# Pacing of the indirect gather DMAs issued from GpSimd in the sparse expert path

A Trainium2 kernel in raw Bass, reviewed for correctness before it was run.

## The reference

~~~python
import numpy as np
import jax
import jax.numpy as jnp
def _softmax(x, axis=-1):
    return jax.nn.softmax(x, axis=axis)
def _gelu(x):
    return jax.nn.gelu(x, approximate=True)
def _silu(x):
    return jax.nn.silu(x)
def _sigmoid(x):
    return jax.nn.sigmoid(x)
def _layernorm(x, axis=-1, eps=1e-05):
    m = jnp.mean(x, axis=axis, keepdims=True)
    v = jnp.var(x, axis=axis, keepdims=True)
    return (x - m) / jnp.sqrt(v + eps)
def _scatter_add(tgt, idx, src, axis=0):
    return tgt.at[idx].add(src)
def _segment_sum(src, seg, n):
    return jax.ops.segment_sum(src, seg, n)
kernel_name = 'mk_hybrid_d1_jaxref_r8_64bb93'
def setup_inputs(seed: int=0):
    np.random.seed(seed)
    _w = jnp.asarray
    def _L0_attn_a_setup():
        import jax, jax.numpy as jnp
        import numpy as np
        HIDDEN = 128
        NHEADS = 16
        HEAD_DIM = HIDDEN // NHEADS
        CONV_K = 4
        EPS = 1e-06
        def _short_conv(x, w):
            K = w.shape[-1]
            L = x.shape[1]
            xp = jnp.pad(x, ((0, 0), (K - 1, 0), (0, 0)))
            y = jnp.zeros_like(x)
            for k in range(K):
                y = y + xp[:, k:k + L, :] * w[:, k]
            return y
        def _l2norm(x):
            n = jnp.sqrt(jnp.sum(x * x, axis=-1, keepdims=True))
            return x / jnp.maximum(n, EPS)
        def _delta_rule(q, k, v, beta):
            b, h, l, dk = q.shape
            dv = v.shape[-1]
            q = q * dk ** (-0.5)
            S0 = jnp.zeros((b, h, dk, dv), dtype=v.dtype)
            def step(S, inp):
                q_t, k_t, v_t, b_t = inp
                v_new = (v_t - jnp.einsum('bhd,bhdm->bhm', k_t, S)) * b_t[..., None]
                S = S + jnp.einsum('bhd,bhm->bhdm', k_t, v_new)
                o_t = jnp.einsum('bhd,bhdm->bhm', q_t, S)
                return (S, o_t)
            ql, kl, vl = (t.transpose(2, 0, 1, 3) for t in (q, k, v))
            bl = beta.transpose(2, 0, 1)
            S, o = jax.lax.scan(step, S0, (ql, kl, vl, bl))
            return (o.transpose(1, 2, 0, 3), S)
        def _reference_tuple_inner(x, Wq, Wk, Wv, Wb, Wo, conv_q, conv_k, conv_v, o_norm_w):
            b, l, _ = x.shape
            q = x @ Wq.T
            k = x @ Wk.T
            v = x @ Wv.T
            beta = jax.nn.sigmoid(x @ Wb.T)
            q = jax.nn.silu(_short_conv(q, conv_q))
            k = jax.nn.silu(_short_conv(k, conv_k))
            v = jax.nn.silu(_short_conv(v, conv_v))
            def to_heads(t):
                return t.reshape(b, l, NHEADS, HEAD_DIM).transpose(0, 2, 1, 3)
            q, k, v = (to_heads(q), to_heads(k), to_heads(v))
            beta = beta.transpose(0, 2, 1)
            q = _l2norm(q)
            k = _l2norm(k)
            o, S = _delta_rule(q, k, v, beta)
            o = o * jax.lax.rsqrt(jnp.mean(o * o, axis=-1, keepdims=True) + EPS) * o_norm_w
            out = o.transpose(0, 2, 1, 3).reshape(b, l, HIDDEN) @ Wo.T
            return (out, S)
        key = jax.random.key(seed)
        ks = jax.random.split(key, 10)
        b, l = (4, 128)
        init = 0.02
        return {'x': jax.random.normal(ks[0], (b, l, HIDDEN), dtype=jnp.float32), 'Wq': jax.random.normal(ks[1], (HIDDEN, HIDDEN), dtype=jnp.float32) * init, 'Wk': jax.random.normal(ks[2], (HIDDEN, HIDDEN), dtype=jnp.float32) * init, 'Wv': jax.random.normal(ks[3], (HIDDEN, HIDDEN), dtype=jnp.float32) * init, 'Wb': jax.random.normal(ks[4], (NHEADS, HIDDEN), dtype=jnp.float32) * init, 'Wo': jax.random.normal(ks[5], (HIDDEN, HIDDEN), dtype=jnp.float32) * init, 'conv_q': jax.random.normal(ks[6], (HIDDEN, CONV_K), dtype=jnp.float32) * 0.3, 'conv_k': jax.random.normal(ks[7], (HIDDEN, CONV_K), dtype=jnp.float32) * 0.3, 'conv_v': jax.random.normal(ks[8], (HIDDEN, CONV_K), dtype=jnp.float32) * 0.3, 'o_norm_w': jnp.ones((HEAD_DIM,), dtype=jnp.float32)}
    _L0_attn_a_in = _L0_attn_a_setup()
    def _L0_attn_b_setup():
        import jax, jax.numpy as jnp
        import numpy as np
        NUM_HEADS = 16
        EPS = 1e-05
        CHUNK = 128
        def _linear_attention(x, Wq, Wk, Wv, Wo, bo):
            B, T, E = x.shape
            H = NUM_HEADS
            d = E // H
            def proj(W):
                return (x @ W.T).reshape(B, T, H, d).transpose(0, 2, 1, 3)
            phi_q = jax.nn.elu(proj(Wq)) + 1.0
            phi_k = jax.nn.elu(proj(Wk)) + 1.0
            V = proj(Wv)
            nC = T // CHUNK
            def to_chunks(a):
                return a.reshape(B, H, nC, CHUNK, d).transpose(2, 0, 1, 3, 4)
            qc, kc, vc = (to_chunks(phi_q), to_chunks(phi_k), to_chunks(V))
            mask = jnp.tril(jnp.ones((CHUNK, CHUNK), x.dtype))
            S0 = jnp.zeros((B, H, d, d), x.dtype)
            z0 = jnp.zeros((B, H, d), x.dtype)
            def step(carry, inp):
                S, z = carry
                q, k, v = inp
                A = jnp.einsum('bhid,bhjd->bhij', q, k) * mask
                num = jnp.einsum('bhij,bhjd->bhid', A, v) + jnp.einsum('bhid,bhde->bhie', q, S)
                den = jnp.sum(A, axis=-1) + jnp.einsum('bhid,bhd->bhi', q, z) + EPS
                out = num / den[..., None]
                S = S + jnp.einsum('bhjd,bhje->bhde', k, v)
                z = z + jnp.sum(k, axis=2)
                return ((S, z), out)
            _, outs = jax.lax.scan(step, (S0, z0), (qc, kc, vc))
            out = outs.transpose(1, 2, 0, 3, 4).reshape(B, H, T, d)
            out = out.transpose(0, 2, 1, 3).reshape(B, T, E)
            return out @ Wo.T + bo
        key = jax.random.key(seed)
        ks = jax.random.split(key, 6)
        B, T, E = (2, 256, 128)
        s = 1.0 / np.sqrt(E)
        return {'x': jax.random.normal(ks[0], (B, T, E), jnp.float32), 'Wq': jax.random.normal(ks[1], (E, E), jnp.float32) * s, 'Wk': jax.random.normal(ks[2], (E, E), jnp.float32) * s, 'Wv': jax.random.normal(ks[3], (E, E), jnp.float32) * s, 'Wo': jax.random.normal(ks[4], (E, E), jnp.float32) * s, 'bo': jnp.zeros((E,), jnp.float32)}
    _L0_attn_b_in = _L0_attn_b_setup()
    def _L0_ffn_setup():
        import jax, jax.numpy as jnp
        import numpy as np
        TOP_K = 2
        key = jax.random.key(seed)
        k1, k2, k3, k4 = jax.random.split(key, 4)
        B, T, D, F, E = (2, 128, 128, 256, 8)
        x = jax.random.normal(k1, (B, T, D), dtype=jnp.float32)
        Wg = jax.random.normal(k2, (D, E), dtype=jnp.float32) * 0.02
        W1 = jax.random.normal(k3, (E, D, F), dtype=jnp.float32) * 0.02
        W2 = jax.random.normal(k4, (E, F, D), dtype=jnp.float32) * 0.02
        return {'x': x, 'Wg': Wg, 'W1': W1, 'W2': W2}
    _L0_ffn_in = _L0_ffn_setup()
    _d = {'L0_attn_a_x': _L0_attn_a_in['x'], 'L0_attn_a_Wq': _L0_attn_a_in['Wq'], 'L0_attn_a_Wk': _L0_attn_a_in['Wk'], 'L0_attn_a_Wv': _L0_attn_a_in['Wv'], 'L0_attn_a_Wb': _L0_attn_a_in['Wb'], 'L0_attn_a_Wo': _L0_attn_a_in['Wo'], 'L0_attn_a_conv_q': _L0_attn_a_in['conv_q'], 'L0_attn_a_conv_k': _L0_attn_a_in['conv_k'], 'L0_attn_a_conv_v': _L0_attn_a_in['conv_v'], 'L0_attn_a_o_norm_w': _L0_attn_a_in['o_norm_w'], 'L0_attn_b_Wq': _L0_attn_b_in['Wq'], 'L0_attn_b_Wk': _L0_attn_b_in['Wk'], 'L0_attn_b_Wv': _L0_attn_b_in['Wv'], 'L0_attn_b_Wo': _L0_attn_b_in['Wo'], 'L0_attn_b_bo': _L0_attn_b_in['bo'], 'L0_ffn_Wg': _L0_ffn_in['Wg'], 'L0_ffn_W1': _L0_ffn_in['W1'], 'L0_ffn_W2': _L0_ffn_in['W2']}
    _x0 = _d['L0_attn_a_x']
    _d['L0_attn_a_x'] = jax.random.normal(jax.random.fold_in(jax.random.key(seed), 1), (8, 512, 128), dtype=_x0.dtype)
    del _x0
    return _d
def reference(L0_attn_a_x, L0_attn_a_Wq, L0_attn_a_Wk, L0_attn_a_Wv, L0_attn_a_Wb, L0_attn_a_Wo, L0_attn_a_conv_q, L0_attn_a_conv_k, L0_attn_a_conv_v, L0_attn_a_o_norm_w, L0_attn_b_Wq, L0_attn_b_Wk, L0_attn_b_Wv, L0_attn_b_Wo, L0_attn_b_bo, L0_ffn_Wg, L0_ffn_W1, L0_ffn_W2):
    def _L0_attn_a_ref(x, Wq, Wk, Wv, Wb, Wo, conv_q, conv_k, conv_v, o_norm_w):
        import jax, jax.numpy as jnp
        import numpy as np
        HIDDEN = 128
        NHEADS = 16
        HEAD_DIM = HIDDEN // NHEADS
        CONV_K = 4
        EPS = 1e-06
        def _short_conv(x, w):
            K = w.shape[-1]
            L = x.shape[1]
            xp = jnp.pad(x, ((0, 0), (K - 1, 0), (0, 0)))
            y = jnp.zeros_like(x)
            for k in range(K):
                y = y + xp[:, k:k + L, :] * w[:, k]
            return y
        def _l2norm(x):
            n = jnp.sqrt(jnp.sum(x * x, axis=-1, keepdims=True))
            return x / jnp.maximum(n, EPS)
        def _delta_rule(q, k, v, beta):
            b, h, l, dk = q.shape
            dv = v.shape[-1]
            q = q * dk ** (-0.5)
            S0 = jnp.zeros((b, h, dk, dv), dtype=v.dtype)
            def step(S, inp):
                q_t, k_t, v_t, b_t = inp
                v_new = (v_t - jnp.einsum('bhd,bhdm->bhm', k_t, S)) * b_t[..., None]
                S = S + jnp.einsum('bhd,bhm->bhdm', k_t, v_new)
                o_t = jnp.einsum('bhd,bhdm->bhm', q_t, S)
                return (S, o_t)
            ql, kl, vl = (t.transpose(2, 0, 1, 3) for t in (q, k, v))
            bl = beta.transpose(2, 0, 1)
            S, o = jax.lax.scan(step, S0, (ql, kl, vl, bl))
            return (o.transpose(1, 2, 0, 3), S)
        def _reference_tuple_inner(x, Wq, Wk, Wv, Wb, Wo, conv_q, conv_k, conv_v, o_norm_w):
            b, l, _ = x.shape
            q = x @ Wq.T
            k = x @ Wk.T
            v = x @ Wv.T
            beta = jax.nn.sigmoid(x @ Wb.T)
            q = jax.nn.silu(_short_conv(q, conv_q))
            k = jax.nn.silu(_short_conv(k, conv_k))
            v = jax.nn.silu(_short_conv(v, conv_v))
            def to_heads(t):
                return t.reshape(b, l, NHEADS, HEAD_DIM).transpose(0, 2, 1, 3)
            q, k, v = (to_heads(q), to_heads(k), to_heads(v))
            beta = beta.transpose(0, 2, 1)
            q = _l2norm(q)
            k = _l2norm(k)
            o, S = _delta_rule(q, k, v, beta)
            o = o * jax.lax.rsqrt(jnp.mean(o * o, axis=-1, keepdims=True) + EPS) * o_norm_w
            out = o.transpose(0, 2, 1, 3).reshape(b, l, HIDDEN) @ Wo.T
            return (out, S)
        return _reference_tuple_inner(x, Wq, Wk, Wv, Wb, Wo, conv_q, conv_k, conv_v, o_norm_w)[0]
    def _L0_attn_b_ref(x, Wq, Wk, Wv, Wo, bo):
        import jax, jax.numpy as jnp
        import numpy as np
        NUM_HEADS = 16
        EPS = 1e-05
        CHUNK = 128
        def _linear_attention(x, Wq, Wk, Wv, Wo, bo):
            B, T, E = x.shape
            H = NUM_HEADS
            d = E // H
            def proj(W):
                return (x @ W.T).reshape(B, T, H, d).transpose(0, 2, 1, 3)
            phi_q = jax.nn.elu(proj(Wq)) + 1.0
            phi_k = jax.nn.elu(proj(Wk)) + 1.0
            V = proj(Wv)
            nC = T // CHUNK
            def to_chunks(a):
                return a.reshape(B, H, nC, CHUNK, d).transpose(2, 0, 1, 3, 4)
            qc, kc, vc = (to_chunks(phi_q), to_chunks(phi_k), to_chunks(V))
            mask = jnp.tril(jnp.ones((CHUNK, CHUNK), x.dtype))
            S0 = jnp.zeros((B, H, d, d), x.dtype)
            z0 = jnp.zeros((B, H, d), x.dtype)
            def step(carry, inp):
                S, z = carry
                q, k, v = inp
                A = jnp.einsum('bhid,bhjd->bhij', q, k) * mask
                num = jnp.einsum('bhij,bhjd->bhid', A, v) + jnp.einsum('bhid,bhde->bhie', q, S)
                den = jnp.sum(A, axis=-1) + jnp.einsum('bhid,bhd->bhi', q, z) + EPS
                out = num / den[..., None]
                S = S + jnp.einsum('bhjd,bhje->bhde', k, v)
                z = z + jnp.sum(k, axis=2)
                return ((S, z), out)
            _, outs = jax.lax.scan(step, (S0, z0), (qc, kc, vc))
            out = outs.transpose(1, 2, 0, 3, 4).reshape(B, H, T, d)
            out = out.transpose(0, 2, 1, 3).reshape(B, T, E)
            return out @ Wo.T + bo
        return _linear_attention(x, Wq, Wk, Wv, Wo, bo)
    def _L0_ffn_ref(x, Wg, W1, W2):
        import jax, jax.numpy as jnp
        import numpy as np
        TOP_K = 2
        B, T, D = x.shape
        E = Wg.shape[-1]
        xt = x.reshape(B * T, D)
        logits = xt @ Wg
        probs = jax.nn.softmax(logits, axis=-1)
        topw, topi = jax.lax.top_k(probs, TOP_K)
        topw = topw / jnp.sum(topw, axis=-1, keepdims=True)
        combine = jnp.sum(jax.nn.one_hot(topi, E, dtype=xt.dtype) * topw[..., None], axis=1)
        h = jax.nn.relu(jnp.einsum('nd,edf->enf', xt, W1))
        y = jnp.einsum('enf,efd->end', h, W2)
        out = jnp.einsum('ne,end->nd', combine, y)
        return out.reshape(B, T, D)
    x = L0_attn_a_x
    x = x + _L0_attn_a_ref(_layernorm(x, axis=-1), L0_attn_a_Wq, L0_attn_a_Wk, L0_attn_a_Wv, L0_attn_a_Wb, L0_attn_a_Wo, L0_attn_a_conv_q, L0_attn_a_conv_k, L0_attn_a_conv_v, L0_attn_a_o_norm_w)
    x = x + _L0_ffn_ref(_layernorm(x, axis=-1), L0_ffn_Wg, L0_ffn_W1, L0_ffn_W2)
    x = x + _L0_attn_b_ref(_layernorm(x, axis=-1), L0_attn_b_Wq, L0_attn_b_Wk, L0_attn_b_Wv, L0_attn_b_Wo, L0_attn_b_bo)
    x = x + _L0_ffn_ref(_layernorm(x, axis=-1), L0_ffn_Wg, L0_ffn_W1, L0_ffn_W2)
    return x
_drawn_inputs = setup_inputs
def setup_inputs(seed=0):
    import zlib
    import numpy as np
    out = dict(_drawn_inputs(seed))
    spreads = {'L0_attn_a_o_norm_w': (1.0, 0.2), 'L0_attn_b_bo': (0.0, 0.1)}
    factors = {'L0_attn_b_Wq': 2.769}
    for name, (base, spread) in spreads.items():
        noise = np.random.default_rng([zlib.crc32(name.encode()), seed]).standard_normal(out[name].shape)
        drawn = base * np.exp(spread * noise) if base else spread * noise
        out[name] = jnp.asarray(drawn.astype(out[name].dtype))
    for name, factor in factors.items():
        out[name] = (out[name] * factor).astype(out[name].dtype)
    return out
~~~

## The kernel before

This version passed the check below.

Parts that the change does not touch are left out, as marked.

~~~python
from contextlib import ExitStack
import concourse.bass as bass
from concourse import mybir
F32 = mybir.dt.float32
F32R = mybir.dt.float32r
I32 = mybir.dt.int32
ALU = mybir.AluOpType
ACT = mybir.ActivationFunctionType
AX_X = mybir.AxisListType.X
B, L, D = 8, 512, 128
H, HD = 16, 8
KC = 4
E, FF = 8, 256
EV = E // 2
CH = 64
NCH = L // CH
NT = B * CH
J = NT // 128
BS = 4
NB = CH // BS
O_GROUPS = ((0, 6), (6, 12), (12, NB))
PAIRS = BS * (BS - 1) // 2
FC = FF // 128
HV = HD + 1
NP = H // 2
HALF_STATE = HD * HV
GROUPS = ((6,), (7, 8), (9, 10), (11, 12), (13, 14))
SPARSE = [r for group in GROUPS for r in group]
DENSE = [r for r in range(2 * NCH) if r not in SPARSE]
GROUP_OF = {r: g for g, group in enumerate(GROUPS) for r in group}
TILE = 128
ROOM = [NT * len(group) + TILE for group in GROUPS]
TILES = [2 * NT * len(group) // TILE + E - 1 for group in GROUPS]
MOST_TILES = max(TILES)
PAIRS_AT = [(g, first, min(2, TILES[g] - first)) for g in range(len(GROUPS)) for first in range(0, TILES[g], 2)]
MIXES = E + 1
WARM = (4, 14, 6, 3, 3, 3, 3)
LN_EPS, DELTA_EPS, LIN_EPS = 1e-5, 1e-6, 1e-5
QSCALE = float(HD) ** -0.5
# ... lines 40 to 50 left out
def build(nc, d, out):
    with ExitStack() as ctx:
        def sb(name, shape, dtype=F32):
            return ctx.enter_context(nc.sbuf_tensor(name, shape, dtype))
        def sem(name):
            return ctx.enter_context(nc.semaphore(name))
# ... lines 57 to 183 left out
        lower = sb("lower", [128, E, E])
        row_at = sb("row_at", [128, len(SPARSE), 2, J], I32)
        back_at = sb("back_at", [128, len(SPARSE), 2, J], I32)
        gate_of = sb("gate_of", [128, len(SPARSE), 2, J])
        total = sb("total", [1, 1])
        SLOTS = max(map(len, GROUPS))
# ... lines 190 to 195 left out
        mask = left_mem[:, 0:SLOTS * J * E].rearrange("p (c j e) -> p c j e", c=SLOTS, j=J)
        ahead = left_mem[:, 96:96 + SLOTS * (J + 1) * E].rearrange("p (c j e) -> p c j e", c=SLOTS, j=J + 1)
        sel_row = left_mem[:, 224:288].rearrange("p (s j e) -> p s j e", s=2, j=J)
        sel_gate = left_mem[:, 288:352].rearrange("p (s j e) -> p s j e", s=2, j=J)
        row_sum = left_mem[:, 352:352 + SLOTS * 2 * J].rearrange("p (c s j) -> p c s j", c=SLOTS, s=2)
        gate_part = left_mem[:, 376:384].rearrange("p (s j) -> p s j", s=2)
        STEPS = max(ROOM) // TILE
# ... lines 203 to 217 left out
        BUFFERS = 6
        ROWS_WHY = "a tile starts inside its expert's room, and a pad starts at an expert's count, which is less than the room by a tile"
        EXPERT_WHY = "a tile's expert is the number of experts, of seven, whose tiles start at or below it"
# ... lines 221 to 234 left out
        bank = ctx.enter_context(nc.psum_tensor("bank", [128, 8, 512], F32))
        TB, QB, KB, MB, XB, ZB, YB = 0, 1, 2, 3, 4, 5, 7
# ... lines 237 to 239 left out
        def y_bank(e, wide):
            return YB if wide and e % 2 else XB
        s_qkv = nc.dram_tensor("s_qkv", [NCH, 3, B, D, CH], F32, kind="Internal").ap()
        s_beta = nc.dram_tensor("s_beta", [NCH, B, H, CH], F32, kind="Internal").ap()
        s_o = nc.dram_tensor("s_o", [B, H, HD, CH], F32, kind="Internal").ap()
        s_x = nc.dram_tensor("s_x", [NCH, 128, J * D], F32, kind="Internal").ap()
        s_xs = [nc.dram_tensor(f"s_xs{g}", [E * ROOM[g], D], F32, kind="Internal").ap() for g in range(len(GROUPS))]
        s_ys = [nc.dram_tensor(f"s_ys{g}", [TILE * TILES[g], D], F32, kind="Internal").ap()
# ... lines 248 to 296 left out
        scattered = [sem(f"scattered_{k}") for k in range(2)]
        gathered = [sem(f"gathered_{k}") for k in range(2)]
        rows_loaded = [sem(f"rows_loaded_{k}") for k in range(BUFFERS)]
        weights_loaded = [sem(f"weights_loaded_{k}") for k in range(BUFFERS)]
# ... lines 301 to 303 left out
        TAPS = [slice(KC, 2 * KC), slice(2 * KC, 3 * KC + 1), slice(0, KC)]
        FIRST_SILU = {(0, 0): 1, (0, 1): 2, (0, 2): 3, (1, 0): 4, (1, 1): 5, (1, 2): 6}
        FIRST_QK = {(0, "k"): 1, (0, "q"): 2, (1, "k"): 3, (1, "q"): 4}
        FIRST_PROJECTED = {(0, "k"): 1, (0, "v"): 2, (0, "beta"): 3, (0, "q"): 4, (1, "k"): 6, (1, "v"): 7, (1, "beta"): 5, (1, "q"): 8}
        FIRST_BANKS = [dict(k=KB, v=ZB, beta=XB, q=QB), dict(k=MB, v=ZB + 1, beta=XB, q=ZB)]
        WEIGHTS = [(w1, d["w1"]), (wo_a[:], d["wo_a"]), (onorm[:], d["onorm"]), (wg[:], d["wg"]),
# ... lines 310 to 312 left out
        POOL_ALL = 11
        HALF = CH // 2
        FIRST = [i * (BS - 1) - i * (i - 1) // 2 for i in range(BS)]
        LATER = [[(a, max(i + 1, 2 * a)) for a in range(BS // 2) if 2 * a + 1 > i] for i in range(BS - 1)]
        PRE_OPS = 2 + (BS - 1) + 2 * (BS - 1)
        GROUP_OPS = BS + 4
        NG = len(O_GROUPS)
        ROUTE_OPS = 10
        CONSTS, SELECT_OPS, TABLE_OPS = 5 + 2 * len(GROUPS), 8, 20
        PAIRS_OF = len(PAIRS_AT)
# ... lines 323 to 331 left out
        def same_parity(r):
            return len([k for k in SPARSE if k < r and k % 2 == r % 2])
        def scaled_even(n):
            return EV * (n - NCH + 2)
        block = ctx.enter_context(nc.Block())
        @block.sync
        def _(sp):
# ... lines 339 to 544 left out
            def store_sparse(r):
                sp.wait_ge(combined, 2 * (SPARSE.index(r) + 1))
                at = rows_at[r].rearrange("p j d -> p (j d)") if r >= NCH - 1 else x_r[:].rearrange("p j d -> p (j d)")
                if r < NCH:
# ... lines 549 to 687 left out
            sp.wait_ge(last_stored, 2 * 16 * (len(DENSE) - N1))
            sp.wait_ge(out_stored, 16 * len([r for r in SPARSE if r >= NCH]))
        @block.gpsimd
        def _(pool):
# ... lines 692 to 717 left out
            nc.gpsimd.affine_select(before[:], every[:], [[1, 128]], ALU.is_ge, 0.0, -1, -1).then_inc(pool_ready, 1)
            keys, values = wv[:, 0:HD], wv[:, HD:2 * HD]
            by_step = wv[:].rearrange("p f (a n j) -> p f a j n", a=BS // 2, j=2)
            k_step = pin[:, 0].rearrange("p d (a n j) -> p d a j n", a=BS // 2, j=2)
            q_step = q_p[:].rearrange("p d (a n j) -> p d a j n", a=BS // 2, j=2)
            turned = q_t[:].rearrange("p (a n j) d -> p n a j d", a=BS // 2, j=2)
            def delta_keys(c):
                base = PRE_OPS * c
                pool.wait_ge(k_loaded, 16 * (c + 1))
                pool.wait_ge(beta_loaded, 16 * (c + 1))
                if due(c):
                    pool.wait_ge(staged, 6 * c)
                tt(keys, pin[:, 0], bc(beta_p[:], 1, HD), ALU.mult).then_inc(pre, 1)
                pool.wait_ge(pre, base + 1)
                for i in range(BS - 1):
                    for a, j in LATER[i]:
                        to = FIRST[i] + j - i - 1
                        last = tt(kk[:, :, to:to + 2 * a + 2 - j], by_step[:, 0:HD, a, j - 2 * a:],
                                  bc(k_step[:, :, i // 2, i % 2], 2, 2 * a + 2 - j), ALU.mult)
                    last.then_inc(pre, 1)
                pool.wait_ge(v_loaded, 16 * (c + 1))
                tt(values, pin[:, 1], bc(beta_p[:], 1, HD), ALU.mult).then_inc(pre, 1)
            def delta_solve(c):
                base = PRE_OPS * c + 2 + BS - 1
                pool.wait_ge(kdot_ready, c + 1)
                for i in range(BS - 1):
                    part = wv_part[:, :, 0:BS - 1 - i]
                    pool.wait_ge(pre, base + 2 * i)
                    tt(part, bc(by_step[:, :, i // 2, i % 2], 2, BS - 1 - i), bc(kdot[:, FIRST[i]:FIRST[i + 1]], 1, 2 * HD), ALU.mult
                       ).then_inc(pre, 1)
                    pool.wait_ge(pre, base + 2 * i + 1)
                    for a, j in LATER[i]:
                        steps = by_step[:, :, a, j - 2 * a:]
                        last = tt(steps, steps, wv_part[:, :, j - i - 1:2 * a + 1 - i], ALU.subtract)
                    last.then_inc(pre, 1)
            def delta_queries(c):
                pool.wait_ge(q_loaded, 16 * (c + 1))
                pool.wait_ge(k_loaded, 16 * (c + 1))
                if due(c):
                    pool.wait_ge(qdot_ready, 2 * c)
                tt(qk[:, :, 0], q_step[:, :, 0, 0], k_step[:, :, 0, 0], ALU.mult)
                tt(qk[:, :, 1:3], bc(q_step[:, :, 0, 1], 2, 2), k_step[:, :, 1], ALU.mult).then_inc(qk_products, 1)
                tt(qk[:, :, 3], q_step[:, :, 1, 0], k_step[:, :, 1, 1], ALU.mult).then_inc(qk_products, 1)
            def delta_outputs(c, g):
                first, end = O_GROUPS[g]
                n, at = slice(first, end), GROUP_OPS * (NG * c + g)
                oq = oq_mem[:, oq_size * (g % 2):oq_size * (g % 2) + (end - first) * BS * HD * (HD + 1)].rearrange(
                    "p (n j m d) -> p n j m d", j=BS, m=HD, d=HD + 1)
                later = later_u[:, :, 0:end - first]
                last_use = NG * c + (0, -1, 1)[g]
                if due(last_use):
                    pool.wait_ge(o_summed, last_use)
                pool.wait_ge(qdot_ready, 2 * (c + 1))
                pool.wait_ge(q_turned, c + 1)
                pool.wait_ge(step, 4 * (NB * c + end))
                if due(at):
                    pool.wait_ge(o_part, at)
                tt(later, u[:, n, :, 2:4].rearrange("p n m i -> p i n m"), bc(qdot[:, 1:3, n], 3, HD), ALU.mult).then_inc(o_part, 1)
                for j in range(BS):
                    s_at = hist[:, first + (j > 0):end + (j > 0), :, :, BS]
                    tt(oq[:, :, j, :, 0:HD], s_at, bc(turned[:, n, j // 2, j % 2], 2, HD), ALU.mult
                       ).then_inc(o_part, 1)
                tt(oq[:, :, 0::2, :, HD].rearrange("p n j m -> p j n m"), u[:, n, :, 0::3].rearrange("p n m j -> p j n m"),
                   bc(qdot[:, 0::3, n], 3, HD), ALU.mult).then_inc(o_part, 1)
                pool.wait_ge(o_part, at + 1)
                tt(oq[:, :, 1, :, HD], later[:, 0], later[:, 1], ALU.add).then_inc(o_part, 1)
                pool.wait_ge(o_part, at + 1 + BS)
                rows = oq.rearrange("p n j m d -> p (n j m) d")
                tt(rows[:, :, HD // 2:HD], rows[:, :, 0:HD // 2], rows[:, :, HD // 2:HD], ALU.add).then_inc(o_part, 1)
            def moe_add(n, e):
                pool.wait_ge(odd_scaled, EV * n + e // 2 + 1)
                if e > 3:
                    pool.wait_ge(odd_added, EV * n + e // 2 - 1)
                tt(x_odd[:], x_odd[:], y_odd[:], ALU.add).then_inc(odd_added, 1)
            def moe_finish(n, even=x2):
                moe_add(n, E - 1)
                pool.wait_ge(odd_added, EV * n + EV - 1)
                pool.wait_ge(added, EV * (n + 1))
                tt(x_odd[:], x_odd[:], even[:], ALU.add).then_inc(odd_added, 1)
            def moe_split(n):
                pool.wait_ge(xT_ready, n + 1)
                tt(xT_l[:], xfT[:], xT_h[:].bitcast(F32), ALU.subtract).then_inc(xT_rest, 1)
            def step1(i, ahead=True, out=True, moe=True):
                n = i - 2
                if ahead:
                    delta_keys(i + 1)
                    delta_solve(i + 1)
                delta_outputs(i, 0)
                if ahead:
                    delta_queries(i + 1)
                if moe:
                    moe_add(n, 3)
                delta_outputs(i, 1)
                if moe:
                    moe_add(n, 5)
                if out and ahead:
                    moe_split(i - 1)
                delta_outputs(i, 2)
                if moe:
                    moe_finish(n, y_even)
            def columns_cleared():
                pool.wait_ge(w1_split, 2)
                for g in range(2):
                    column = oq_mem[:, oq_size * g:oq_size * (g + 1)].rearrange("p (n j m d) -> p n j m d", j=BS, m=HD, d=HD + 1)
                    nc.gpsimd.memset(column[:, :, BS - 1, :, HD], 0.0).then_inc(oq_cleared, 1)
            delta_queries(0)
            delta_keys(1)
            delta_solve(1)
            delta_outputs(0, 0)
            columns_cleared()
            delta_queries(1)
            delta_outputs(0, 1)
            delta_outputs(0, 2)
            step1(1, moe=False)
            with pool.Fori(2, NCH - 1) as i:
                step1(i)
            step1(NCH - 1, ahead=False)
            def lin_keep(c):
                pool.wait_ge(xb_loaded, 16 * (c + 2))
                if c:
                    pool.wait_ge(x3_ready, c)
                tt(x_keep[:], x_b[:], bc(bo_rows[:], 1, J), ALU.add).then_inc(kept, 1)
            def scatter(r):
                k, g = SPARSE.index(r), GROUP_OF[r]
                pool.wait_ge(rows_ready, k + 1)
                pool.wait_ge(xf_ready, J * (r + 1))
                pool.wait_ge(o_part, NG * GROUP_OPS * NCH)
                for s in range(2):
                    for j in range(J):
                        nc.gpsimd.indirect_dma_start(
                            s_xs[g], bass.IndirectOffsetOnAxis(ap=row_at[:, k, s, j:j + 1], axis=0),
                            xf_at[r % 2][:, j], None).then_inc(scattered[r % 2], 16)
            def gather(r):
                k, g = SPARSE.index(r), GROUP_OF[r]
                last = max(p for p in range(PAIRS_OF) if PAIRS_AT[p][0] == g)
                for b in range(len(ys)):
                    pool.wait_ge(tile_stored[b], 16 * len([p for p in range(last + 1) if p % len(ys) == b]))
                pool.wait_ge(tabled, TABLE_OPS * (g + 1))
                if k >= 2:
                    pool.wait_ge(combined, 2 * (k - 1))
                for s in range(2):
                    for j in range(J):
                        nc.gpsimd.indirect_dma_start(
                            gathered_at[k % 2][:, s, j], None, s_ys[g],
                            bass.IndirectOffsetOnAxis(ap=back_at[:, k, s, j:j + 1], axis=0)).then_inc(gathered[k % 2], 16)
            lin_keep(0)
            scatter(6)
            lin_keep(1)
            scatter(7)
            scatter(8)
            lin_keep(2)
            scatter(9)
            lin_keep(3)
            gather(6)
            scatter(10)
            lin_keep(4)
            gather(7)
            scatter(11)
            lin_keep(5)
            gather(8)
            scatter(12)
            lin_keep(6)
            scatter(13)
            gather(9)
            scatter(14)
            lin_keep(7)
            gather(10)
            gather(11)
            gather(12)
            gather(13)
            gather(14)
        @block.scalar
        def _(act):
            def norm_centre(src, dst, neg_mean, c, mean_ready, centred):
                for j in range(J):
                    nc.scalar.activation(dst[:, j], src[:, j], ACT.Copy, scale=-1.0 / D, accum_out=neg_mean[:, j:j + 1]
                                         ).then_inc(mean_ready, 1)
                for j in range(J):
                    act.wait_ge(mean_ready, J * c + j + 1)
                    nc.scalar.activation(dst[:, j], src[:, j], ACT.Identity, bias=neg_mean[:, j:j + 1]).then_inc(centred, 1)
            def norm_rstd(dst, square_sum, rstd, own, c, centred, squared, log, ready, apart=squares):
                for j in range(J):
                    act.wait_ge(centred, J * own + j + 1)
                    nc.scalar.activation(apart[:, j], dst[:, j], ACT.Square, accum_out=square_sum[:, j:j + 1]
                                         ).then_inc(squared, 1)
                act.wait_ge(squared, J * (own + 1))
                nc.scalar.activation(rstd[:], square_sum[:], ACT.Ln, bias=eps_ln[:], scale=1.0 / D).then_inc(log, 1)
                act.wait_ge(log, c + 1)
                nc.scalar.activation(rstd[:], rstd[:], ACT.Exp, scale=-0.5).then_inc(ready, 1)
            def norm_scale(dst, rstd, c, ready, done):
                act.wait_ge(ready, c + 1)
                for j in range(J):
                    nc.scalar.activation(dst[:, j], dst[:, j], ACT.Copy, scale=rstd[:, j:j + 1]).then_inc(done, 1)
            def xn_centre(c):
                act.wait_ge(x_loaded, 16 * c)
                act.wait_ge(xn_transposed, c)
                norm_centre(x_in, xn, neg_mean, c - 2, mean_ready, xn_centred)
            def xn_rstd(c):
                norm_rstd(xn, square_sum, rstd, c - 2, c, xn_centred, xn_squared, rstd_log, rstd_ready)
            def xn_scale(c):
                norm_scale(xn, rstd, c, rstd_ready, xn_ready)
            def prep_xn(c):
                xn_centre(c)
                xn_rstd(c)
                xn_scale(c)
            def first_lin_centre():
                act.wait_ge(xb_loaded, 16 * 2)
                act.wait_ge(xn_transposed, NCH)
                norm_centre(x_b, xn, neg_mean, NCH - 2, mean_ready, xn_centred)
            def first_lin_rstd():
                norm_rstd(xn, square_sum, rstd, NCH - 2, NCH, xn_centred, xn_squared, rstd_log, rstd_ready)
            def first_lin_scale():
                norm_scale(xn, rstd, NCH, rstd_ready, xn_ready)
            def lin_rstd(c):
                act.wait_ge(mv_ready, J * (c + 2))
                nc.scalar.activation(rstd[:], mv[:, :, 1], ACT.Ln, bias=eps_ln[:]).then_inc(rstd_log, 1)
                act.wait_ge(rstd_log, NCH + c + 1)
                nc.scalar.activation(rstd[:], rstd[:], ACT.Exp, scale=-0.5).then_inc(rstd_ready, 1)
            def delta_turn(c):
                act.wait_ge(q_loaded, 16 * (c + 1))
                if due(c):
                    act.wait_ge(o_part, NG * GROUP_OPS * c)
                nc.scalar.copy(q_t[:].rearrange("p t d -> p d t"), q_p[:]).then_inc(q_turned, 1)
            def delta_stage(c, late):
                if late:
                    if due(c):
                        act.wait_ge(step, 4 * NB * c - 1)
                else:
                    act.wait_ge(pre, PRE_OPS * (c + 1))
                    act.wait_ge(taps_low, len(TAPS))
                    if due(c):
                        act.wait_ge(step, 4 * (NB * c - NB // 2) - 1)
                n = slice(NB // 2 * late, NB // 2 * late + NB // 2)
                steps = wv[:].rearrange("p f (a n j) -> p a n f j", a=BS // 2, j=2)
                for a in range(BS // 2):
                    last = nc.scalar.activation(nw[late][:, :, a], steps[:, a, n, 0:HD], ACT.Copy, scale=-1.0)
                last.then_inc(staged, 1)
                for a in range(BS // 2):
                    last = nc.scalar.copy(k_now[late].rearrange("p d (n a j) -> p a d n j", a=BS // 2, j=2)[:, a],
                                          pin[:, 0].rearrange("p d (a n j) -> p a d n j", a=BS // 2, j=2)[:, a, :, n])
                last.then_inc(staged, 1)
                for a in range(BS // 2):
                    last = nc.scalar.copy(prod[:, n, a, :, HD], steps[:, a, n, HD:2 * HD])
                last.then_inc(staged, 1)
            def prep_xnT(c, first=False, tb=KB):
                act.wait_ge(xn_transposed, c + 1)
                if due(4 * c):
                    act.wait_ge(projected, 4 * c)
                if not first:
                    for x in (xnT_h, xnT_l):
                        nc.scalar.copy(x[:, :, 0:KC - 1], x[:, :, CH:CH + KC - 1]).then_inc(halo_kept, 1)
                    act.wait_ge(halo_kept, 2 * c)
                nc.scalar.copy(xnT_h[:, :, KC - 1:], bank[:, tb, :].rearrange("p (b t) -> p b t", b=B)
                               ).then_inc(xnT_ready, 1)
            def timed(x, a):
                return x.rearrange("p (b n a j) -> p a (b n) j", b=B, a=BS // 2, j=2)[:, a].rearrange("p (b n) j -> p b n j", b=B)
            def paired(x, a):
                return x.rearrange("p (b a n j) -> p a b n j", b=B, a=BS // 2, j=2)[:, a]
            def prep_silu(c, z):
                act.wait_ge(projected, 4 * c + z + 1)
                if due(16 * c):
                    act.wait_ge((q_stored, k_stored, v_stored)[z], 16 * c)
                for a in range(BS // 2):
                    last = nc.scalar.activation(paired(qkv[:, z], a), timed(bank[:, (QB, KB, QB)[z], :], a), ACT.Silu)
                last.then_inc(silu_ready, 1)
            def prep_beta(c):
                act.wait_ge(projected, 4 * c + 4)
                if due(16 * c):
                    act.wait_ge(beta_stored, 16 * c)
                for a in range(BS // 2):
                    last = nc.scalar.activation(paired(beta_T[:], a), timed(bank[0:H, KB, :], a), ACT.Exp, scale=-1.0)
                last.then_inc(beta_exp, 1)
                act.wait_ge(beta_exp, c + 1)
                nc.scalar.activation(beta_T[:], beta_T[:], ACT.Ln, bias=one_col[0:H]).then_inc(beta_log, 1)
                act.wait_ge(beta_log, c + 1)
                nc.scalar.activation(beta_T[:], beta_T[:], ACT.Exp, scale=-1.0).then_inc(beta_ready, 1)
            def prep_square(c):
                act.wait_ge(silu_ready, 3 * c + 2)
                nc.scalar.activation(sq, qkv[:, 0:2], ACT.Square).then_inc(squared, 1)
            def prep_norm(c):
                act.wait_ge(norms, c + 1)
                nc.scalar.activation(rqk[:], bank[:, QB:QB + 2, :], ACT.Relu, bias=neg_l2[:]).then_inc(norm_max, 1)
                act.wait_ge(norm_max, c + 1)
# ... lines 1001 to 1077 left out
            def lin_xT(c):
# ... lines 1079 to 1081 left out
                nc.scalar.copy(xbT, bank[:, YB if c else KB, :]).then_inc(xnT_ready, 1)
            def step1(i, prep=True, out=True, moe=True, tail=True, ahead=True, far=True, dense=True, staging=True):
                c, o, n = i + 2, i - 1, i - 2
                if moe:
                    moe_expert(n, 0)
                if staging:
                    delta_stage(i, True)
                if moe and tail:
                    moe_scale(n - 1, 7, wide=False)
                if moe:
# ... lines 1092 to 1128 left out
                if not dense:
                    first_lin_centre()
                if ahead:
                    delta_stage(i + 1, False)
                if out:
# ... lines 1134 to 1138 left out
                if prep:
                    prep_beta(c)
                if out and dense:
                    moe_split(o)
                if not dense:
# ... lines 1144 to 1294 left out
            step1(NCH - 2, prep=False, far=False)
            step1(NCH - 1, prep=False, ahead=False, far=False, dense=False)
            moe_scale(5, 7, wide=False)
            lin_xT(0)
# ... lines 1299 to 1573 left out
        def _(pe):
            def normed_of(c):
                return max(FIRST_QK[0, "k"], FIRST_QK[0, "q"]) if isinstance(c, int) and c == 2 else 2 * c
            def prep_transpose(c, tb=KB):
                pe.wait_ge(xn_ready, J * (c + 1))
# ... lines 1579 to 1612 left out
            def out_norms(c):
                pe.wait_ge(o_squared, c + 1)
                if due(c):
                    pe.wait_ge(routed, c)
                    pe.wait_ge(lsub_ready, c)
                    pe.wait_ge(gate_ready, c)
                if isinstance(c, int) and c > SPARSE[0]:
                    routed_away(c)
                nc.tensor.matmul(bank[:, MB, :], ones_block[:], osq[:], start=True, stop=True).then_inc(o_norms, 1)
# ... lines 1622 to 1627 left out
            def moe_transpose(n):
                pe.wait_ge(xf_ready, J * (n + 1))
                for j in range(J):
                    last = nc.tensor.transpose(bank[:, MB, 128 * j:128 * j + 128], (xf_at[n % 2] if isinstance(n, int) and n >= SPARSE[0] else xf)[:, j], ident[:])
                last.then_inc(xf_transposed, 1)
            def moe_route(n):
# ... lines 1634 to 1651 left out
            def moe_down(n, e, wide=True, first=False):
                pe.wait_ge(hid_ready, FC * (E * n + e + 1))
                if e % 2 == 0 and wide and not first:
                    pe.wait_ge(even_scaled, scaled_even(n) + e // 2)
                elif e % 2 == 0:
# ... lines 1657 to 1670 left out
            def moe_expert(n, e, wide=True, first=False):
                moe_up(n, e)
                if e >= 1:
                    moe_down(n, e - 1, wide, first and e <= 2)
            def lin_turn(c):
                pe.wait_ge(xn_ready, J * (NCH + c + 1))
# ... lines 1677 to 1739 left out
            def first_project(c, name):
# ... lines 1741 to 1743 left out
                if c == 0:
                    pe.wait_ge(taps_low, dict(k=1, beta=2, v=2, q=3)[name])
                if c and name == "beta":
                    pe.wait_ge(beta_exp, c)
                if c and name == "q":
                    pe.wait_ge(silu_ready, FIRST_SILU[0, 1])
                terms = [(3 * KC, slice(KC - 1, KC - 1 + CH))] if name == "beta" else [
# ... lines 1751 to 1826 left out
            def routed_away(n):
                pe.wait_ge(gate_ready, n)
                pe.wait_ge(rows_ready, len([r for r in SPARSE if r < n]))
                full = len([group for group in GROUPS if group[-1] < n])
                if full:
                    pe.wait_ge(tabled, TABLE_OPS * (full - 1) + 2)
            def lin_numer(c, j):
                pe.wait_ge(att_ready, J * c + j + 1)
                if j == 0:
                    pe.wait_ge(v_ready, 2 * (c + 1))
                    pe.wait_ge(ktok_ready, 2 * min(c + 1, NCH - 1))
                    if c:
                        pe.wait_ge(state_ready, 2 * c)
                if j == 1 and c:
                    routed_away(NCH + c)
                elif j == 1:
# ... lines 1843 to 1846 left out
                for n in range(NP):
                    for p in range(2):
                        last = nc.tensor.matmul(o[p][:, 2 * HV * n:2 * HV * n + 2 * HV], att[:, j % 2, n // 4, p, n % 4],
                                                v_bd[:, 2 * j + p, n].rearrange("p r e -> p (r e)"), start=(n == 0),
                                                stop=(c == 0 and n == NP - 1), skip_group_check=True)
                if c:
                    for p in range(2):
# ... lines 1854 to 1883 left out
            def place(r):
                k, g = SPARSE.index(r), GROUP_OF[r]
                pe.wait_ge(selected, SELECT_OPS * (k + 1))
                pe.wait_ge(pool_ready, POOL_ALL + CONSTS)
# ... lines 1888 to 1890 left out
                for h in halves:
                    last = nc.tensor.matmul(place_at[h], every[:, h], ahead[:, slot(r), 0:J], start=False, stop=True,
                                            skip_group_check=True)
                if r == GROUPS[g][-1]:
                    for h in halves:
                        last = nc.tensor.matmul(count_at[h], every[:, h], ahead[:, slot(r), J], start=True, stop=True,
                                                skip_group_check=True)
                last.then_inc(positioned, 1)
# ... lines 1899 to 1944 left out
            def dense_down(n, e):
                pe.wait_ge(hid_ready, FC * (E * n + e + 1))
                if n == N1 and e == 1:
                    pe.wait_ge(odd_scaled, EV * n)
                if e > 1 or n > N1:
# ... lines 1950 to 2311 left out
        def _(dve):
# ... lines 2313 to 2340 left out
            def delta_products(c, n, first=False):
                for g, (begin, _) in enumerate(O_GROUPS):
                    if g and n == begin - 1 and not first:
                        dve.wait_ge(o_part, GROUP_OPS * (NG * (c - 1) + g + 1))
                if n:
# ... lines 2346 to 2455 left out
            def moe_mix(n, e):
# ... lines 2457 to 2459 left out
                else:
                    dve.wait_ge(gate_taken, n + 1)
                if e == E - 2 and due(EV * n):
                    dve.wait_ge(odd_added, EV * n)
                for j in range(J):
# ... lines 2465 to 2474 left out
            def dense_mix(n, e):
# ... lines 2476 to 2483 left out
                for j in range(J):
                    last = stt(x2[:, j], bank[:, y_bank(e, True), 128 * j:128 * j + 128], gate_now[:, j, e:e + 1],
                               x2[:, j] if e else rows_at[dense_route(n)][:, j], ALU.mult, ALU.add)
                    if e == E - 1 and j == J // 2 - 1:
                        last.then_inc(mixed, 1)
                last.then_inc(mixed, 1)
# ... lines 2490 to 2551 left out
            dve.wait_ge(pool_ready, POOL_ALL)
            def between(i, blk, gap, prep, out, moe, ahead, dense):
                c, o, n = i + 2, i - 1, i - 2
                at = (blk, gap)
# ... lines 2556 to 2567 left out
                elif at == (4, 0):
                    if ahead:
                        delta_kdot(i + 1)
                elif at == (6, 1):
# ... lines 2572 to 2596 left out
                elif at == (15, 0):
                    if moe:
                        moe_mix(n, 6)
                    if out and dense:
                        moe_pick(o, close=True)
                elif at == (15, 1):
                    if out and dense:
                        moe_pick_sum(o, close=True)
                elif at == (15, 3):
                    if out and dense:
                        moe_pick_inverse(o)
                    delta_sum(i, 0)
                    if out and dense:
                        moe_weights(o, close=True)
                    if prep:
                        prep_qk(c)
            def between_first(blk, gap):
# ... lines 2614 to 2618 left out
                elif at == (15, 3):
                    delta_sum(0, 0)
                    prep_qk(2)
            def step1(i, prep=True, out=True, moe=True, ahead=True, first=False, dense=True):
                def gap(blk, at):
                    if first:
                        between_first(blk, at)
                    else:
                        between(i, blk, at, prep, out, moe, ahead, dense)
                delta_take(i, first)
                for blk in range(NB):
# ... lines 2630 to 2665 left out
            step1(NCH - 2, prep=False)
            step1(NCH - 1, prep=False, ahead=False, dense=False)
            def lin_pre(c):
                dve.wait_ge(xb_loaded, 16 * (c + 2))
# ... lines 2670 to 2697 left out
            def lin_out(c, j):
                dve.wait_ge(numer, J * c + j + 1)
                if c and j == 0:
                    dve.wait_ge(lin_transposed, c)
                src = bank[:, numer_bank(c, j), 0:H * HV].rearrange("p (h e) -> p h e", h=H)
# ... lines 2703 to 2730 left out
            def select(n):
                k, ranks = SPARSE.index(n), routing(True)[0]
                done = SELECT_OPS * k
                dve.wait_ge(route, ROUTE_OPS * n + 8)
# ... lines 2735 to 2737 left out
                ts(mask[:, slot(n)], ranks, 1.5, None, ALU.is_lt).then_inc(selected, 1)
                nc.vector.tensor_copy(ahead[:, slot(n), 0], ahead[:, slot(n) - 1, J] if slot(n) else expert_part[:, GROUP_OF[n]]
                                      ).then_inc(selected, 1)
                dve.wait_ge(selected, done + 2)
                stt(sel[:, slot(n), 1], ranks, 1.5, sel[:, slot(n), 0], ALU.is_lt, ALU.subtract).then_inc(selected, 1)
                for j in range(J):
                    dve.wait_ge(selected, done + (3 if j == 0 else 4 + j))
                    tt(ahead[:, slot(n), j + 1], ahead[:, slot(n), j], mask[:, slot(n), j], ALU.add).then_inc(selected, 1)
            def rows(n):
                k = SPARSE.index(n)
                dve.wait_ge(positioned, k + 1)
                dve.wait_ge(selected, SELECT_OPS * k + 4)
# ... lines 2750 to 2754 left out
            def gates(n):
                k = SPARSE.index(n)
                dve.wait_ge(positioned, k + 1)
                moe_pick(n, close=True)
# ... lines 2759 to 2767 left out
            def table(g):
# ... lines 2769 to 2771 left out
                counts, number = low["counts"], tile_number[one, 0:many]
                dve.wait_ge(positioned, SPARSE.index(GROUPS[g][-1]) + 1)
                tt(counts, count_at, expert_at[:, g], ALU.subtract).then_inc(tabled, 1)
                nc.vector.tensor_copy(pad_at[:, g], count_at[one]).then_inc(tabled, 1)
# ... lines 2776 to 2801 left out
            def back(g):
                k, count = SPARSE.index(GROUPS[g][0]), len(GROUPS[g])
                rows_of = slice(0, 2 * J * count)
                dve.wait_ge(tabled, TABLE_OPS * g + 17)
# ... lines 2806 to 2813 left out
            def combine(n):
                k, x = SPARSE.index(n), rows_at[n]
                dve.wait_ge(gathered[k % 2], 16 * 2 * J * (k // 2 + 1))
                for s in range(2):
                    if s:
# ... lines 2819 to 3017 left out
def kernel(**inputs):
# ... lines 3019 to 3029 left out
    arrays = {
# ... lines 3031 to 3035 left out
        "onorm": np.tile(a("attn_a_o_norm_w"), H)[:, None],
# ... lines 3037 to 3052 left out
    d = {k: nc.dram_tensor("in_" + k, v.shape, mybir.dt.from_np(v.dtype), kind="ExternalInput").ap()
         for k, v in arrays.items()}
    out = nc.dram_tensor("out_x", (NCH, 128, J * D), F32, kind="ExternalOutput").ap()
# ... lines 3056 to 3060 left out
~~~

## The change

The eight indirect gathers that bring one route's expert outputs back were issued in one burst. For routes 8 to 12 the change paces them. From the third DMA on, the GpSimd queue first waits on `gathered[k % 2]` until all but one of the gathers already issued have been counted, so about two are in flight and other DMA traffic can interleave. Routes 6 and 7, and the last two routes, keep the burst.

~~~diff
--- before.py
+++ after.py
@@ -854,10 +854,13 @@
                     pool.wait_ge(tile_stored[b], 16 * len([p for p in range(last + 1) if p % len(ys) == b]))
                 pool.wait_ge(tabled, TABLE_OPS * (g + 1))
                 if k >= 2:
                     pool.wait_ge(combined, 2 * (k - 1))
+                ahead = 16 * 2 * J * (k // 2)
                 for s in range(2):
                     for j in range(J):
+                        if NCH <= r < SPARSE[-2] and J * s + j >= 2:
+                            pool.wait_ge(gathered[k % 2], ahead + 16 * (J * s + j - 1))
                         nc.gpsimd.indirect_dma_start(
                             gathered_at[k % 2][:, s, j], None, s_ys[g],
                             bass.IndirectOffsetOnAxis(ap=back_at[:, k, s, j:j + 1], axis=0)).then_inc(gathered[k % 2], 16)
             lin_keep(0)
~~~

## The check

The check is the build for the chip, then a run in the instruction-level simulator with its race detector on. The run must end, and the outputs must be finite and agree with the reference within bounds. The ways it can end:

A. it passes
B. a data race: two accesses to the same memory (SBUF, PSUM or DRAM) that nothing orders, a PSUM bank conflict among them
C. a semaphore race: a wait that different increments can meet, or an increment or clear that is not ordered with a wait and can change what the wait sees
D. deadlock or hang: instructions wait on each other for ever, whether the build finds the cycle, the simulator stops, or the run times out
E. NaN or inf turns up in an output or on the way
F. wrong values: finite, but they differ from the reference by more than the check allows
G. a read of memory that was never written or still holds another tile's data, or an access out of bounds
H. the build refuses the kernel: no space, an operand or instruction that the hardware rules do not allow, or a check of the builder such as low-precision accumulation
I. the chip stops the program with an error

## The review, before the run

**Constants.** `J = NT // 128 = 8*64/128 = 4`, so a gather is 8 DMAs and adds 128 to its semaphore. `SPARSE` is 6..14, `NCH` is 8 and `SPARSE[-2]` is 13. The new wait therefore runs for r = 8..12, that is k = 2..6.

**Base count.** `ahead = 16 * 2 * J * (k // 2)` gives 128, 128, 256, 256, 384 for k = 2..6. On each parity, k//2 earlier gathers of 128 each precede, so the base is right. It has been reached when the gather starts. `pool.wait_ge(combined, 2 * (k - 1))` means the combine of k-2 is done, and that combine waited for `16 * 2 * J * (k // 2 + 1)` at its own k, which is the same number. No earlier increment on this parity is still in flight.

**Reachability and hang.** With m = `J * s + j`, the wait is for base + 16(m-1) after m DMAs have been issued, which can add 16m. Every wait is reachable from DMAs already issued by the same engine, and they wait on nothing more. The largest m is 7, which needs 96 of 112. No cycle arises; the following scatters only start later.

**Data.** `gathered_at[k % 2]` is written by the eight DMAs at disjoint `[:, s, j]`. The combine reads it after the full count. Reuse is guarded by `combined`. `s_ys[g]` is read after the `tile_stored[b]` waits and `back_at` after `tabled`; these lines are unchanged. No data access depends on the new waits, so they add no data race and cannot change values.

**Names.** The local `ahead` shadows the buffer view `ahead` only inside `gather`, which does not use that view. The matmuls in `place` and the adds in `select` still see the outer one.

**The doubtful place: which increments meet the new wait.** Take r = 8: k = 2, semaphore `gathered[0]`, base 128. DMAs 0 and 1 are issued with no wait between them. At m = 2 the queue waits for 144. DMA 0 brings the count from 128 to 144, but so does DMA 1 if it finishes first, and so does a mixture of their partial increments. At m = 3 the wait is for 160 with three DMAs issued, so any two of them suffice. The same holds for every m up to 7 and for all five paced routes.

The Trainium skill's page "DMA: Bandwidth & Descriptors" says that a DMA's 16 increments come from engines finishing independently. It says that two DMAs in flight on one semaphore can fill each other's count, and asks for one semaphore per in-flight slot. Being on one GpSimd queue does not order the completions.

The visible older code keeps to this. `rows_loaded` and `weights_loaded` have one semaphore per buffer, `tile_stored[b]` has one per buffer, and `gathered` and `scattered` have one per parity. Before the change, the visible wait on `gathered`, in `combine`, asked for the total of everything issued on that parity, which only one set of increments can meet. The new waits ask for a partial total while two DMAs are outstanding.

As a throttle this would do no numerical harm, because only the number in flight matters. A detector that asks whether a wait has a unique set of increments would still report it. Two alternating semaphores, or a depth of one (wait for 16m before DMA m), would avoid it. The remaining doubt is whether the simulator treats DMAs of one queue as completing in order. If so, 144 belongs to DMA 0 alone and the kernel passes.

**Build, bounds, numerics.** No new operand, shape, tile or arithmetic appears. The only new instructions are semaphore waits.

Least trust: `pool.wait_ge(gathered[k % 2], ahead + 16 * (J * s + j - 1))`.

Chances: A 0.32, B 0.03, C 0.60, D 0.02, E 0.00, F 0.01, G 0.01, H 0.01, I 0.00

Forecast: C

## The result

The version failed with a semaphore race.

~~~text
SemaphoreRace: Pool (I-3287) waits for semaphore $232 gathered_0 >= 144, which can be met by Pool (I-3281) (incremented it to 144) and also by Pool (I-3284) (incremented it to 160): on hardware the wait may pass after either.
~~~

## The repair

A later version passed the same check. Against the failing version:

~~~diff
--- before.py
+++ after.py
@@ -852,20 +852,20 @@
                 last = max(p for p in range(PAIRS_OF) if PAIRS_AT[p][0] == g)
                 for b in range(len(ys)):
                     pool.wait_ge(tile_stored[b], 16 * len([p for p in range(last + 1) if p % len(ys) == b]))
                 pool.wait_ge(tabled, TABLE_OPS * (g + 1))
                 if k >= 2:
                     pool.wait_ge(combined, 2 * (k - 1))
                 ahead = 16 * 2 * J * (k // 2)
                 for s in range(2):
                     for j in range(J):
-                        if NCH <= r < SPARSE[-2] and J * s + j >= 2:
-                            pool.wait_ge(gathered[k % 2], ahead + 16 * (J * s + j - 1))
+                        if NCH <= r < SPARSE[-2] and j % 2 == 0 and s + j:
+                            pool.wait_ge(gathered[k % 2], ahead + 16 * (J * s + j))
                         nc.gpsimd.indirect_dma_start(
                             gathered_at[k % 2][:, s, j], None, s_ys[g],
                             bass.IndirectOffsetOnAxis(ap=back_at[:, k, s, j:j + 1], axis=0)).then_inc(gathered[k % 2], 16)
             lin_keep(0)
             scatter(6)
             lin_keep(1)
             scatter(7)
             scatter(8)
             lin_keep(2)
~~~

## Why

**The fault** is the new pair of lines in `gather`:

`if NCH <= r < SPARSE[-2] and J * s + j >= 2:`
`pool.wait_ge(gathered[k % 2], ahead + 16 * (J * s + j - 1))`

Before DMA number m = `J * s + j`, the queue has already issued m DMAs of this gather. All of them increment the same semaphore. The wait asks for 16(m-1) above the base, one DMA short of what has been issued, so it does not say which DMA may still be missing.

**The message in numbers.** `gathered_0` is the semaphore of even k. `ahead` is 128 for k = 2, 256 for k = 4 and 384 for k = 6. The value 144 is 128 + 16, which only k = 2 (r = 8) with m = 2 gives, so I-3287 carries the wait written before the DMA of s = 0, j = 2.

Two DMAs stand before it in that gather, j = 0 and j = 1, with no wait between them. In the simulator's count they bring the semaphore from 128 to 144 and then to 160, which are the two values given for I-3281 and I-3284. Nothing fixes which of the two lands first, so either can be the one that satisfies `>= 144`. The checker names exactly these two.

The base is not at fault. The wait on `combined` puts the combine of k = 0 before this gather. That combine waited for `16 * 2 * J * (k // 2 + 1)` = 128, so the eight older increments are all in.

The other paced waits have the same form. At m = 3 the wait is for 160 with three DMAs issued. The message names only the first wait of this kind; whether the checker would report the rest is not shown.

**The repair** changes the condition and the value:

`if NCH <= r < SPARSE[-2] and j % 2 == 0 and s + j:`
`pool.wait_ge(gathered[k % 2], ahead + 16 * (J * s + j))`

Waits now stand only before m = 2, 4 and 6, and ask for base + 32, + 64 and + 96. At each of them that is the total of every DMA issued so far on this semaphore. Only one set of increments reaches it, so completion order no longer matters. The next pair is issued only after the wait, so at most two DMAs of the gather are in flight.

The value is the essential half. The `j % 2 == 0` part keeps a depth of two; waiting for 16m before every DMA would also be unambiguous but would allow one in flight (not run).

This cures the wait rather than hiding it: when it passes, the DMAs it counts are complete. The price is that each pair drains fully before the next begins, where the failing version was meant to slide one DMA at a time.

**Not involved:** the line that sets `ahead`, the waits on `tile_stored`, `tabled` and `combined`, and the DMA call itself. The repair leaves them as they were.

**Not settled:** the run shows no output values from the failing version, and nothing printed shows whether either pacing gains time.

## On a chip

On a chip the early pass is possible: the Trainium skill's page "DMA: Bandwidth & Descriptors" says a DMA's 16 increments come from engines that finish independently, and that two DMAs in flight on one semaphore can fill each other's count. The code as printed lets no data access rest on these waits, since the combine waits for the full 128 per gather and the destinations are disjoint, so wrong values would not be expected from them. The harm would be a looser throttle: half of DMA 0 and half of DMA 1 already make 144, and a third DMA is then issued with both unfinished (not run).

## The review in hindsight

The review was right. The deciding step was to stop at the value itself: "DMA 0 brings the count from 128 to 144, but so does DMA 1 if it finishes first". It reached this by counting the increments outstanding at the wait rather than asking only whether the value could be reached. The tool's message names the same wait, the same 144 and the same two increments.

It also closed the near alternatives with code. The base was shown to be settled through the `combined` wait, and data access was shown not to depend on the new waits, which kept B and F low.

The one doubt it kept open was whether the simulator treats DMAs of one queue as completing in order. The message answers it for this wait: the increments of two DMAs issued from Pool one after the other, with no wait between them, count as unordered. Its suggested depth of one differs from the repair, which drains pairs, but rests on the same rule of waiting for the total issued.

## What to carry to other kernels

When a change adds a wait on a DMA semaphore in the middle of a burst, compare the waited value with the sum of all increments issued so far on it. If the value is smaller and no earlier wait has already settled it, several DMAs can meet it, even when one queue issues them all and even when the wait only paces traffic. Consider waiting for the full total issued, or a semaphore per in-flight slot, and check that nothing else can increment that semaphore before the wait passes.
